# A change to a kernel

A Trainium2 kernel in raw Bass. Each change is traced through the code before it is run; then its result is given, and at the end why.

## The inputs

From the reference program:

~~~python
kernel_name = 'mk_gnn_ffn_d1_gnn_r8_36d904'
_drawn_inputs = setup_inputs
def setup_inputs(seed: int=0):
    np.random.seed(seed)
    _w = jnp.asarray
    def _rec_inputs():
        import jax
        import jax.numpy as jnp
        _gk = jax.random.key(seed)
        x = -0.0002117 + 1 * jax.random.normal(jax.random.fold_in(_gk, 1), (1250, 512), jnp.float32)
        src = jax.random.randint(jax.random.fold_in(_gk, 2), (40000,), 0, 1250, jnp.int32)
        dst = jax.random.randint(jax.random.fold_in(_gk, 3), (40000,), 0, 1250, jnp.int32)
        _o = jnp.argsort(dst, stable=True)
        src = src[_o]
        dst = dst[_o]
        return (x, src, dst)
    x, src, dst = _rec_inputs()
    def _L0_gnn_setup():
        import jax, jax.numpy as jnp
        import numpy as np
        N_NODES = 6250
        N_EDGES = 50000
        IN_DIM = 512
        OUT_DIM = 512
        key = jax.random.key(seed)
        k1, k2, k3, k4 = jax.random.split(key, 4)
        x = jax.random.normal(k1, (N_NODES, IN_DIM), dtype=jnp.float32)
        edge_index = jax.random.randint(k2, (2, N_EDGES), 0, N_NODES, dtype=jnp.int64)
        W = jax.random.normal(k3, (OUT_DIM, IN_DIM), dtype=jnp.float32) / np.sqrt(IN_DIM)
        b = jax.random.normal(k4, (OUT_DIM,), dtype=jnp.float32) * 0.01
        return {'x': x, 'edge_index': edge_index, 'W': W, 'b': b}
    _L0_gnn_all = _L0_gnn_setup()
    _L0_gnn_in = {k: v for k, v in _L0_gnn_all.items() if k in ('W', 'b')}
    del _L0_gnn_all
    def _L0_ffn_setup():
        import jax, jax.numpy as jnp
        import numpy as np
        B, T, D = (4, 1024, 512)
        E, F, CAP = (8, 256, 512)
        key = jax.random.key(seed)
        ks = jax.random.split(key, 6)
        s = 0.02
        return {'x': jax.random.normal(ks[0], (B, T, D), dtype=jnp.float32), 'Wr': jax.random.normal(ks[1], (D, E), dtype=jnp.float32) * s, 'W1': jax.random.normal(ks[2], (E, D, F), dtype=jnp.float32) * s, 'b1': jax.random.normal(ks[3], (E, F), dtype=jnp.float32) * s, 'W2': jax.random.normal(ks[4], (E, F, D), dtype=jnp.float32) * s, 'b2': jax.random.normal(ks[5], (E, D), dtype=jnp.float32) * s}
    _L0_ffn_all = _L0_ffn_setup()
    _L0_ffn_in = {k: v for k, v in _L0_ffn_all.items() if k in ('Wr', 'W1', 'b1', 'W2', 'b2')}
    del _L0_ffn_all
    return {'x': x, 'src': src, 'dst': dst, 'L0_gnn_W': _L0_gnn_in['W'], 'L0_gnn_b': _L0_gnn_in['b'], 'L0_ffn_Wr': _L0_ffn_in['Wr'], 'L0_ffn_W1': _L0_ffn_in['W1'], 'L0_ffn_b1': _L0_ffn_in['b1'], 'L0_ffn_W2': _L0_ffn_in['W2'], 'L0_ffn_b2': _L0_ffn_in['b2']}
def setup_inputs(seed=0):
    import zlib
    import numpy as np
    out = dict(_drawn_inputs(seed))
    spreads = {}
    factors = {'L0_gnn_b': 8.0,
     'L0_ffn_Wr': 8.0,
     'L0_ffn_W1': 8.0,
     'L0_ffn_b1': 52.506,
     'L0_ffn_W2': 8.0,
     'L0_ffn_b2': 64.0}
    for name, (base, spread) in spreads.items():
        noise = np.random.default_rng([zlib.crc32(name.encode()), seed]).standard_normal(out[name].shape)
        drawn = base * np.exp(spread * noise) if base else spread * noise
        out[name] = jnp.asarray(drawn.astype(out[name].dtype))
    for name, factor in factors.items():
        out[name] = (out[name] * factor).astype(out[name].dtype)
    return out
~~~

## The kernel

This version passes the check below. Parts that the changes do not touch are left out, as marked.

~~~python
from contextlib import ExitStack
import numpy as np
import concourse.bass as bass
from concourse import mybir
ALU = mybir.AluOpType
ACT = mybir.ActivationFunctionType
AX = mybir.AxisListType
F32 = mybir.dt.float32
F32R = mybir.dt.float32r
F16 = mybir.dt.float16
I32 = mybir.dt.int32
P = 128
EPS = 1e-5
ROUND = 12582912.0
def gnn_ffn(nc, x, src, dst, gnn_W, gnn_b, Wr, W1, b1, W2, b2, out):
    N, D = x.shape
    E = src.shape[0]
    NX, _, F = W1.shape
    KC = D // P
    FC = F // P
    TP = 125
    T = N // TP
    CAP = min(512, N)
    ROW = E // TP
    WIN = 10
    NW = N // WIN
    HC = 3
    SLOT = HC * P
    NCH = NW * HC
    NB = 5
    WB = NW // NB
    CB = WB * HC
    GW = 5
    KEYS = WIN + 2
    NK = T * WIN
    SETS = [(0, 3), (3, 5)]
    NROOM = 272
    NPARTS = [(0, 2 * CB), (2 * CB, NROOM), (NROOM, NCH)]
    HSCALE = 16384.0
    G16 = 16
    ROUNDS = 7
    SPLIT = [(0, 120), (120, TP)]
    NU = 5
    TG = [(0, 4), (4, 8), (8, 10)]
    assert T * TP == N and TP * ROW == E and NX * G16 == P and NW <= P and NB * WB == NW
    with ExitStack() as ctx:
        def sb(name, shape, dt):
            return ctx.enter_context(nc.sbuf_tensor(name, shape, dt))
        def sem(name):
            return ctx.enter_context(nc.semaphore(name))
        ident = sb("ident", [P, P], F32)
        ident16 = sb("ident16", [P, P], F16)
        ones = sb("ones", [P, P], F32)
        ones16 = sb("ones16", [P, P], F16)
        blk = sb("blk", [P, P], F32)
        win0 = sb("win0", [P, 1], F32)
# ... lines 57 to 64 left out
        junk = sb("junk", [P, 1], F32)
# ... lines 66 to 71 left out
        wsc = sb("wsc", [P, 8, KC], F32)
# ... lines 73 to 87 left out
        inv_bc = sb("inv_bc", [TP, D], F32)
        onesr = sb("onesr", [1, P], F32R)
        brow = sb("brow", [1, 2, D], F32R)
        base = (nc.sbuf_base + 63) // 64 * 64
        plan = {}
        def at(name, shape, dt, off):
            size = int(np.prod(shape[1:])) * (2 if dt == F16 else 4)
            plan[name] = (off, off + size)
            return nc.alloc_sbuf_tensor_at(name, shape, dt, offset=base + off)
        def end(name):
            return (plan[name][1] + 63) // 64 * 64
        AT = at("AT", [P, T, N + 6], F16, 0)
        XNh = at("XNh", [P, 2, KC, TP], F32R, 0)
        XNl = at("XNl", [P, 2, KC, TP], F32R, end("XNh"))
        WTh = at("WTh", [P, KC, D], F32R, end("XNl"))
        WTl = at("WTl", [P, KC, D], F32R, end("WTh"))
        assert end("WTl") <= end("AT")
        HB = at("HB", [TP, T, D], F32, end("AT"))
        OHM = at("OHM", [P, P, NCH], F16, end("HB"))
        OHN = at("OHN", [P, NK, NROOM], F16, end("OHM"))
# ... lines 108 to 115 left out
        ek16 = at("ek16", [NW, 2, SLOT], F16, end("ek"))
        dscale = at("dscale", [P, 2, KC, P], F32, end("ek16"))
# ... lines 118 to 137 left out
        LG = at("LG", [P, N], F32, end("Wrl"))
# ... lines 139 to 149 left out
        HG = at("HG", [P, 2, 512], F32, end("W2l0"))
        assert end("Hh") <= plan["HB"][0] and end("HG") <= plan["OHM"][0]
        Hl = at("Hl", [P, 2, FC, N], F32R, end("W2l1"))
        EX = at("EX", [P, N], F32, end("Hl"))
        GE = at("GE", [P, N], F16, end("EX"))
        U = at("U", [TP, NU, D], F32, end("GE"))
        assert end("U") <= room, (end("U"), room)
        CL = at("CL", [P, N], F16, end("Hh"))
# ... lines 158 to 163 left out
        banks = [ctx.enter_context(nc.psum_tensor(f"bank{i}", [P, 512], F32)) for i in range(3)]
        TR = banks[0:2]
        psX = ctx.enter_context(nc.psum_tensor("psX", [P, 3, 512], F32))
        psY = ctx.enter_context(nc.psum_tensor("psY", [P, 2, 512], F32))
        H = [banks[2], psY[:, 0, :]]
        O4 = [banks[0], banks[1], banks[2], psY[:, 0, :]]
        psB = psY[0:TP, 1, :]
        psS = psY[:, 1, :]
        LP = [psX[:, 2, :], psY[:, 0, :], banks[2]]
        psS16 = psS.bitcast(F16)
        AB = [psX, psY]
        s_dst = sem("s_dst")
        s_x = [sem(f"s_x{i}") for i in range(5)]
        s_W = sem("s_W")
        s_gb = sem("s_gb")
        s_ident = sem("s_ident")
        s_const = sem("s_const")
        s_link = sem("s_link")
        s_diag = sem("s_diag")
        s_rowps = sem("s_rowps")
        s_rr = sem("s_rr")
        s_grow = sem("s_grow")
        s_start = sem("s_start")
        s_gath = sem("s_gath")
        s_ek = sem("s_ek")
        s_kps = sem("s_kps")
        s_key = sem("s_key")
        s_ssq = sem("s_ssq")
        s_gbT = sem("s_gbT")
        s_babs = sem("s_babs")
        s_wroot = sem("s_wroot")
        s_wscale = sem("s_wscale")
        s_var = sem("s_var")
        s_std = sem("s_std")
        s_nmr = sem("s_nmr")
        s_xn = sem("s_xn")
        s_tr = sem("s_tr")
        s_hi = sem("s_hi")
        s_lo = sem("s_lo")
        s_bc = sem("s_bc")
        s_bcv = sem("s_bcv")
        s_h = sem("s_h")
        s_hb = sem("s_hb")
        s_pad = sem("s_pad")
        s_blk = sem("s_blk")
        s_m = sem("s_m")
        s_n = sem("s_n")
        s_set = sem("s_set")
# ... lines 212 to 279 left out
        PIECES = [(f, a, b) for a, b in ((0, 500), (500, 1000), (1000, N)) for f in range(FC)]
        TURNS = {2: {7: 0}, 3: {9: 1}, 4: {}, 5: {4: 2}, 6: {7: 3}, 7: {9: 4}, 8: {11: 5}, 10: {6: 6}}
        NP = len(PIECES)
# ... lines 283 to 325 left out
        def _(pool):
            pool.memset(ident[:], 0.0).then_inc(s_ident, 1)
            pool.memset(ones16[:], 1.0).then_inc(s_const, 1)
            pool.wait_ge(s_ident, 1)
            pool.affine_select(out=ident[:], in_=ident[:], compare_op=ALU.not_equal, fill=1.0, base=0,
                               pattern=[[-1, P]], channel_multiplier=1).then_inc(s_ident, 1)
            pool.iota(win0[:], pattern=[[0, 1]], base=0, channel_multiplier=WIN,
                      allow_small_or_imprecise_dtypes=True).then_inc(s_const, 1)
            pool.memset(ones[:], 1.0).then_inc(s_const, 1)
            pool.memset(OHM[:, TP:P, :].rearrange("p a c -> p (a c)"), 0.0).then_inc(s_pad, 1)
            pool.wait_ge(s_rr, 1)
# ... lines 337 to 345 left out
            pool.iota(rowid[:], pattern=[[0, 1]], base=0, channel_multiplier=1,
                      allow_small_or_imprecise_dtypes=True).then_inc(s_blk, 1)
            blk_v = blk[:].rearrange("p (g j) -> p g j", j=G16)
            pool.wait_ge(s_blk, 2)
# ... lines 350 to 354 left out
            for b in range(NB):
# ... lines 356 to 358 left out
                for t in (2 * b, 2 * b + 1):
                    own = AT[0:TP, t, t * TP:(t + 1) * TP]
                    pool.tensor_tensor(own, own, ident16[0:TP, 0:TP], ALU.add).then_inc(s_own, 1)
            pool.wait_ge(s_flag, 1)
            general = pool.value_load(flag[0:1, 0:1], min_val=0, max_val=1)
            with pool.If(general):
                pool.iota(iota_n[:], pattern=[[1, N]], base=0, channel_multiplier=0,
                          allow_small_or_imprecise_dtypes=True).then_inc(s_giota, 1)
            pool.wait_ge(s_counts, 1)
            pool.memset(b2z[:], 0.0).then_inc(s_b2z, 1)
            def low(to, full, high, done):
                pool.tensor_tensor(to, full, high.bitcast(F32), ALU.subtract).then_inc(done, 1)
            def low_w1(e):
                if e >= 2:
                    pool.wait_ge(s_mm1, NP * (e - 1))
                pool.wait_ge(s_w1h, e + 1)
                pool.wait_ge(s_w1n[e % 2], 16 * (e // 2 + 1))
                low(W1l[e % 2][:], W1n[:, e % 2, :, :], W1h[e % 2][:], s_w1l)
            def low_w2(e):
                if e >= 2:
                    pool.wait_ge(s_mm2, T * (e - 1))
                pool.wait_ge(s_w2h, e + 1)
                pool.wait_ge(s_w2n[e % 2], 16 * (e // 2 + 1))
                low(W2l[e % 2][:], W2n[:, e % 2, :, :], W2h[e % 2][:], s_w2l)
# ... lines 383 to 396 left out
        def _(act):
# ... lines 398 to 400 left out
            for c in range(KC):
                if c:
                    act.wait_ge(s_ssq, c)
                act.activation(Wsq[:], Wn[:, c, :], ACT.Square, accum_out=wsc[:, 0, c:c + 1]).then_inc(s_ssq, 1)
            act.wait_ge(s_ssq, KC)
            act.activation(wsc[:, 1, :], wsc[:, 0, :], ACT.Sqrt, scale=float(D)).then_inc(s_wroot, 1)
            def root(g):
                act.wait_ge(s_var, g + 1)
                act.activation(rstd[:, 1, 2 * g:2 * g + 2], rstd[:, 0, 2 * g:2 * g + 2], ACT.Sqrt).then_inc(s_std, 1)
            def norm(t):
                act.wait_ge(s_nmr, t // 2 + 1)
                act.activation(HB[:, t, :], HB[:, t, :], ACT.Identity, bias=nmr[:, t:t + 1],
                               scale=rstd[:, 2, t:t + 1]).then_inc(s_xn, 1)
            def high_w(c):
                act.wait_ge(s_tr, c + 1)
                act.activation(WTh[:, c, :], TR[c % 2][:], ACT.Copy).then_inc(s_hi, 1)
            def high_x(t):
                act.wait_ge(s_tr, KC + t + 1)
                if t >= 2:
                    act.wait_ge(s_h, t - 1)
                act.activation(XNh[:, t % 2, :, :].rearrange("p a c -> p (a c)"), TR[t % 2][:, 0:KC * TP],
                               ACT.Copy).then_inc(s_hi, 1)
            def hidden(t):
                act.wait_ge(s_h, t + 1)
                act.activation(HB[:, t, :], H[t % 2][0:TP, :], ACT.Copy).then_inc(s_hb, 1)
            for g in range(3):
                root(g)
            for c in range(KC):
                high_w(c)
            norm(0)
            norm(1)
            for t in range(T):
                high_x(t)
                if t + 2 < T:
                    norm(t + 2)
                if t < 2:
                    root(t + 3)
                if t >= 1:
                    hidden(t - 1)
            hidden(T - 1)
            for b in range(NB):
                for k, (g0, g1) in enumerate(SETS):
                    if 2 * b + k == 2 * NB - 2:
                        continue
                    act.wait_ge(s_set, 2 * b + k + 1)
                    ps = AB[k][0:TP, :, 0:GW * NK].rearrange("p g (w q d) -> p q g w d", q=T, d=WIN)
                    d0 = (b * 5 + g0) * GW * WIN
                    for q in range(T):
                        to = AT[0:TP, q, d0:d0 + (g1 - g0) * GW * WIN].rearrange("p (g w d) -> p g w d", w=GW, d=WIN)
                        last = act.activation(to, ps[:, q], ACT.Copy, accum_out=degp[:, q, 2 * b + k:2 * b + k + 1])
                    last.then_inc(s_at, 1)
            act.wait_ge(s_counts, 1)
            act.activation(dis[:, 2, :], dis[:, 1, :], ACT.Sqrt).then_inc(s_droot, 1)
            act.wait_ge(s_dis, 1)
            for t in range(T):
                act.activation(HDh[:, t, :], HB[:, t, :], ACT.Copy, scale=dis[:, 3, t:t + 1]).then_inc(s_hdh, 1)
            def high_w1(e):
                if e >= 2:
                    act.wait_ge(s_mm1, NP * (e - 1))
                elif e == 0:
                    act.wait_ge(s_hdl, T)
                else:
                    act.wait_ge(s_agg, T)
                act.wait_ge(s_w1n[e % 2], 16 * (e // 2 + 1))
                act.activation(W1h[e % 2][:], W1n[:, e % 2, :, :], ACT.Copy).then_inc(s_w1h, 1)
            def high_w2(e):
                if e >= 2:
                    act.wait_ge(s_mm2, T * (e - 1))
                act.wait_ge(s_w2n[e % 2], 16 * (e // 2 + 1))
                act.activation(W2h[e % 2][:], W2n[:, e % 2, :, :], ACT.Copy).then_inc(s_w2h, 1)
            def root2(t):
                act.wait_ge(s_var2, t + 1)
                act.activation(rs2[:, 1, t:t + 1], rs2[:, 0, t:t + 1], ACT.Sqrt).then_inc(s_std2, 1)
            def norm2(t):
                act.wait_ge(s_nmr2, t + 1)
                if t >= 2:
                    act.wait_ge(s_tr2, t - 1)
                act.activation(xn2[:, t % 2, :], X1[:, t, :], ACT.Identity, bias=rs2[:, 3, t:t + 1],
                               scale=rs2[:, 2, t:t + 1]).then_inc(s_xn2, 1)
            def high_x2(t):
                act.wait_ge(s_tr2, t + 1)
                act.activation(XTh[:, :, t * TP:(t + 1) * TP],
                               TR[t % 2][:, 0:KC * TP].rearrange("p (c n) -> p c n", c=KC), ACT.Copy).then_inc(s_hi2, 1)
            for t in range(T):
                if t >= 2:
# ... lines 486 to 531 left out
        def _(dve):
            chain = [0]
            def link(ins):
                chain[0] += 1
                ins.then_inc(s_link, 1)
                dve.wait_ge(s_link, chain[0])
            dve.wait_ge(s_ident, 2)
            link(dve.tensor_copy(ident16[:], ident[:]))
            dve.wait_ge(s_dst, 32)
            dve.tensor_scalar(diag16[:], ident16[0:TP, 0:TP], dst_e[:, 0:1], None, ALU.mult).then_inc(s_diag, 1)
            def stats(t):
                dve.wait_ge(s_x[t // 2], 32)
                link(dve.bn_stats(bn[:, t, :], HB[:, t, :]))
                link(dve.bn_aggr(mv[:, t, :], bn[:, t, :]))
            def variances(g):
                a, b = 2 * g, 2 * g + 2
                dve.tensor_scalar(rstd[:, 0, a:b], mv[:, a:b, 1], EPS, None, ALU.add).then_inc(s_var, 1)
            def scales(g):
                a, b = 2 * g, 2 * g + 2
                dve.wait_ge(s_std, g + 1)
                link(dve.reciprocal(rstd[:, 2, a:b], rstd[:, 1, a:b]))
                dve.scalar_tensor_tensor(nmr[:, a:b], mv[:, a:b, 0], -1.0, rstd[:, 2, a:b], ALU.mult,
                                         ALU.mult).then_inc(s_nmr, 1)
            dve.wait_ge(s_rowps, 1)
            dve.wait_ge(s_const, 3)
            link(dve.tensor_scalar(cmp16[0:TP, 0:TP], psS[0:TP, 0:TP], win0[0:TP, :], None, ALU.is_lt, ALU.add,
                                   accum_out=sm[0:TP, 0:1]))
            link(dve.tensor_scalar(sm[0:TP, 1:2], sm[0:TP, 0:1], -1.0, 0.0, ALU.add, ALU.max))
            dve.tensor_copy(smi[0:TP, 0:1], sm[0:TP, 1:2]).then_inc(s_rr, 1)
            for t in range(2):
                stats(t)
            variances(0)
            dve.wait_ge(s_grow, 16)
            link(dve.tensor_copy(grow16[:], grow[:]))
            link(dve.tensor_scalar(cmp16[:], grow16[:], win0[0:TP, :], None, ALU.is_lt, ALU.add,
                                   accum_out=sm[0:TP, 2:3]))
            link(dve.scalar_tensor_tensor(sm[0:TP, 3:4], sm[0:TP, 1:2], float(ROW), sm[0:TP, 2:3], ALU.mult, ALU.add))
            link(dve.tensor_scalar(sm[0:TP, 4:5], sm[0:TP, 3:4], float(E - SLOT), None, ALU.min))
            dve.tensor_copy(smi[0:NW, 1:2], sm[0:NW, 4:5]).then_inc(s_start, 1)
            dve.wait_ge(s_gbT, 1)
            link(dve.tensor_scalar(wsc[:, 2, :], psS[:, 256:256 + KC], -1.0, None, ALU.mult))
            link(dve.tensor_tensor(wsc[:, 3, :], psS[:, 256:256 + KC], wsc[:, 2, :], ALU.max))
            dve.wait_ge(s_wroot, 1)
            link(dve.scalar_tensor_tensor(wsc[:, 4, :], wsc[:, 1, :], 1e-30, wsc[:, 3, :], ALU.add, ALU.add))
            link(dve.tensor_scalar(wsc[:, 5, :], wsc[:, 4, :], 1.0 / HSCALE, None, ALU.mult))
            link(dve.reciprocal(wsc[:, 6, :], wsc[:, 5, :]))
            link(dve.scalar_tensor_tensor(wsc[:, 7, :], wsc[:, 2, :], -1.0, wsc[:, 6, :], ALU.mult, ALU.mult))
            for c in range(KC):
                dve.tensor_scalar(Wn[:, c, :], Wn[:, c, :], wsc[:, 6, c:c + 1], None, ALU.mult).then_inc(s_wscale, 1)
            for c in range(KC):
                dve.tensor_scalar(dscale[:, 0, c, :], ident[:], wsc[:, 7, c:c + 1], None, ALU.mult)
                last = dve.tensor_scalar(dscale[:, 1, c, :], ident[:], wsc[:, 5, c:c + 1], None, ALU.mult)
            last.then_inc(s_wscale, 1)
            def pair(g):
                stats(2 * g)
                stats(2 * g + 1)
                variances(g)
            pair(1)
            scales(0)
            pair(2)
            dve.wait_ge(s_gath, 32)
            link(dve.tensor_scalar(ek[:, 0, :], gd[:], win0[0:NW, :], None, ALU.subtract))
            link(dve.tensor_scalar(ek[:, 0, :], ek[:, 0, :], -1.0, float(WIN), ALU.max, ALU.min))
            link(dve.tensor_scalar(ek[:, 1, :], gs[:], 1.0 / TP, 0.5 / TP - 0.5, ALU.mult, ALU.add))
            link(dve.tensor_scalar(ek[:, 2, :], ek[:, 1, :], ROUND, -ROUND, ALU.add, ALU.add))
            dve.scalar_tensor_tensor(ek16[:, 0, :], ek[:, 2, :], -float(TP), gs[:], ALU.mult, ALU.add).then_inc(s_ek, 1)
            dve.scalar_tensor_tensor(ek16[:, 1, :], ek[:, 2, :], float(KEYS), ek[:, 0, :], ALU.mult,
                                     ALU.add).then_inc(s_ek, 1)
            def low_w(c):
                dve.wait_ge(s_hi, c + 1)
                dve.tensor_tensor(WTl[:, c, :], TR[c % 2][:], WTh[:, c, :].bitcast(F32), ALU.subtract).then_inc(s_lo, 1)
            def low_x(t):
                dve.wait_ge(s_hi, KC + t + 1)
                dve.tensor_tensor(XNl[:, t % 2, :, :].rearrange("p a c -> p (a c)"), TR[t % 2][:, 0:KC * TP],
                                  XNh[:, t % 2, :, :].rearrange("p a c -> p (a c)").bitcast(F32),
                                  ALU.subtract).then_inc(s_lo, 1)
            def bias_row():
                dve.wait_ge(s_bc, 1)
                dve.tensor_copy(onesr[:], ones[0:1, :])
                link(dve.tensor_copy(brow[:, 0, :], H[0][0:1, :]))
                dve.tensor_tensor(brow[:, 1, :], H[0][0:1, :], brow[:, 0, :].bitcast(F32),
                                  ALU.subtract).then_inc(s_bcv, 1)
                dve.tensor_copy(inv_bc[:], H[1][0:TP, :]).then_inc(s_bcv, 1)
            low_w(0)
            low_w(1)
            dve.wait_ge(s_kps, 1)
            for k, to in ((0, keyM), (1, keyN)):
                last = dve.tensor_copy(to[:, 0:NCH].rearrange("p (w h) -> p h w", h=HC),
                                       psS16[:, k * HC * (NW + 1):(k + 1) * HC * (NW + 1)].rearrange(
                                           "p (h w) -> p h w", h=HC)[:, :, 0:NW])
            link(last)
            between = {1: (low_w, 2), 4: (low_w, 3), 7: (low_x, 0), 8: (scales, 1), 9: (bias_row,), 12: (pair, 3),
                       18: (low_x, 1), 20: (scales, 2), 26: (pair, 4), 30: (scales, 3), 36: (low_x, 2), 40: (scales, 4),
                       54: (low_x, 3), 71: (low_x, 4), 88: (low_x, 5), 105: (low_x, 6), 122: (low_x, 7),
                       TP + 26: (low_x, 8), TP + 53: (low_x, 9)}
            def aside(j):
                if j in between:
                    step, *which = between[j]
                    step(*which)
            for j in range(TP):
                dve.tensor_scalar(OHM[:, j, :], keyM[:, 0:NCH], float(j), None, ALU.is_equal).then_inc(s_m, 1)
                aside(j)
            for n0, n1 in NPARTS:
                if n0 == NROOM:
                    dve.wait_ge(s_set, 4)
                for n in range(NK):
                    key = float(n // WIN * KEYS + n % WIN)
                    last = dve.tensor_scalar(OHN[:, n, n0 % NROOM:(n1 - 1) % NROOM + 1], keyN[:, n0:n1], key, None,
                                             ALU.is_equal)
                    if n0 == 0:
                        aside(TP + n)
                last.then_inc(s_n, 1)
            dve.wait_ge(s_set, 2 * NB - 1)
            ps = psX[0:TP, :, 0:GW * NK].rearrange("p g (w q d) -> p q g w d", q=T, d=WIN)
            g0, g1 = SETS[0]
            d0 = (NB - 1) * 5 * GW * WIN
            for q in range(T):
                to = AT[0:TP, q, d0:d0 + (g1 - g0) * GW * WIN].rearrange("p (g w d) -> p g w d", w=GW, d=WIN)
                last = dve.tensor_scalar(to, ps[:, q], 1.0, None, ALU.mult, ALU.add,
                                         accum_out=degp[:, q, 2 * NB - 2:2 * NB - 1])
            last.then_inc(s_at2, 1)
# ... lines 653 to 655 left out
            dve.tensor_reduce(tot[:, 0:1], dis[:, 0, :], AX.X, ALU.add).then_inc(s_tot, 1)
            link(dve.tensor_scalar(dis[:, 1, :], dis[:, 0, :], 1.0, None, ALU.add))
            dve.wait_ge(s_totps, 1)
            dve.tensor_scalar(flag[:, 0:1], psS[0:1, 0:1], float(E), None, ALU.not_equal).then_inc(s_flag, 1)
            dve.wait_ge(s_flag, 1)
            general = dve.value_load(flag[0:1, 0:1], min_val=0, max_val=1)
            with dve.If(general):
# ... lines 663 to 667 left out
                DC = N // 5
                with dve.Fori(0, T) as q:
                    dve.wait_ge(s_gsrc, q + 1)
                    dve.wait_ge(s_gmm, q * (5 * ROW // 2) + 1)
                    dve.tensor_scalar(srcq_f[:], src_f[:], iota_n[:, bass.ds(q * TP, 1)], None,
                                      ALU.subtract).then_inc(s_gsrc, 1)
                    dve.wait_ge(s_gsrc, q + 2)
                    dve.tensor_copy(junk[:, 0:1], win0[:])
                    with dve.Fori(0, 5) as d:
                        with dve.Fori(0, ROW // 2) as c:
                            step = (q * 5 + d) * (ROW // 2) + c
                            dve.wait_ge(s_gmm, step + 1)
                            for k in range(2):
                                dve.tensor_scalar(ohs[:, k, 0:TP], iota_n[:, 0:TP], srcq_f[:, bass.ds(c * 2 + k, 1)],
                                                  None, ALU.is_equal)
                                last = dve.tensor_scalar(ohd[:, k, :], iota_n[:, bass.ds(d * DC, DC)],
                                                         dst_f[:, bass.ds(c * 2 + k, 1)], None, ALU.is_equal)
                            last.then_inc(s_goh, 1)
                        group = q * 5 + d
                        dve.wait_ge(s_gmm, (group + 1) * (ROW // 2) + 1)
                        dve.tensor_copy(atp[:], psS[0:TP, 0:DC]).then_inc(s_gp, 1)
                        dve.wait_ge(s_gp, group * 2 + 1)
                        part = AT[0:TP, bass.ds(q, 1), bass.ds(d * DC, DC)].rearrange("p a n -> p (a n)")
                        part2 = AT2[0:TP, bass.ds(q, 1), bass.ds(d * DC, DC)].rearrange("p a n -> p (a n)")
                        dve.tensor_copy(part, atp[:]).then_inc(s_gp, 1)
                        dve.wait_ge(s_gp, group * 2 + 2)
                        dve.tensor_tensor(part2, atp[:], part, ALU.subtract).then_inc(s_gev, 1)
                dve.wait_ge(s_gev, 5 * T + 1)
                for t in range(T):
# ... lines 697 to 704 left out
                dve.wait_ge(s_gend, 3)
            dve.tensor_copy(junk[:, 0:1], win0[:]).then_inc(s_counts, 1)
            dve.wait_ge(s_droot, 1)
            dve.reciprocal(dis[:, 3, :], dis[:, 2, :]).then_inc(s_dis, 1)
            dve.wait_ge(s_dis, 1)
            for t in range(T):
                dve.wait_ge(s_hdh, t + 1)
                dve.scalar_tensor_tensor(HDl[:, t, :], HB[:, t, :], dis[:, 3, t:t + 1], HDh[:, t, :], ALU.mult,
                                         ALU.subtract).then_inc(s_hdl, 1)
            dve.wait_ge(s_Wr, 16)
            wide = WrN[:].unsqueeze(3).to_broadcast([P, KC, NX, G16])
            link(dve.tensor_copy(Wrh[:], wide))
            dve.tensor_tensor(Wrl[:], wide, Wrh[:].bitcast(F32), ALU.subtract).then_inc(s_wrs, 1)
            dve.wait_ge(s_blk, 2)
            link(dve.tensor_scalar(jcol[:, 1:2], rowid[:], 1.0 / G16, 0.5 / G16 - 0.5, ALU.mult, ALU.add))
# ... lines 720 to 725 left out
            def low_x2(t):
                dve.wait_ge(s_hi2, t + 1)
                to = XTl[:, :, t * TP:(t + 1) * TP]
                dve.tensor_tensor(to, TR[t % 2][:, 0:KC * TP].rearrange("p (c n) -> p c n", c=KC),
                                  XTh[:, :, t * TP:(t + 1) * TP].bitcast(F32), ALU.subtract).then_inc(s_lo2, 1)
            for t in range(T):
                dve.wait_ge(s_agg, t + 1)
# ... lines 733 to 735 left out
                tmp = xn2[:, t % 2, :]
                dve.scalar_tensor_tensor(tmp, H[t % 2][0:TP, :], 0.0, inv_bc[:], ALU.max, ALU.mult).then_inc(s_res, 1)
                dve.wait_ge(s_res, t + 1)
                link(dve.scalar_tensor_tensor(X1[:, t, :], tmp, dis[:, 3, t:t + 1], X1[:, t, :], ALU.mult, ALU.add))
                link(dve.bn_stats(bn2[:, t % 2, :], X1[:, t, :]))
                link(dve.bn_aggr(mv2[:, t, :], bn2[:, t % 2, :]))
                dve.tensor_scalar(rs2[:, 0, t:t + 1], mv2[:, t, 1:2], EPS, None, ALU.add).then_inc(s_var2, 1)
                if t >= 2:
                    low_x2(t - 2)
# ... lines 745 to 750 left out
            dve.wait_ge(s_b1T, 1)
            dve.tensor_copy(b1col[:], psS[:, 256:256 + NX * FC]).then_inc(s_b1c, 1)
            for g, (t0, t1) in enumerate(TG):
                dve.wait_ge(s_lg, g + 1)
# ... lines 755 to 759 left out
            link(dve.tensor_reduce(lows[:, 0, 0:1], mx[:, 4:4 + len(TG)], AX.X, ALU.min))
            dve.tensor_scalar(sel[:, 1:2], sel[:, 0:1], -1.0, None, ALU.mult).then_inc(s_max, 1)
            dve.tensor_tensor(sel[:, 3:4], sel[:, 0:1], lows[:, 0, 0:1], ALU.subtract)
            link(dve.scalar_tensor_tensor(sel[:, 4:5], lows[:, 0, 0:1], -1.0, sel[:, 0:1], ALU.mult, ALU.max))
# ... lines 764 to 766 left out
            for r in range(ROUNDS):
# ... lines 768 to 773 left out
                dve.wait_ge(s_m16, r + 1)
                link(dve.scalar_tensor_tensor(lows[:, r + 1, 0:1], psS[:, 300 + r:301 + r], lows[:, r, 1:2],
                                              lows[:, r, 0:1], ALU.mult, ALU.add))
            low_t, step = lows[:, ROUNDS, 0:1], lows[:, ROUNDS - 1, 1:2]
            link(dve.scalar_tensor_tensor(sel[:, 10:11], low_t, -1.0, low_t, ALU.mult, ALU.max))
            link(dve.scalar_tensor_tensor(sel[:, 11:12], sel[:, 10:11], 1.2e-7, low_t, ALU.mult, ALU.add))
            link(dve.scalar_tensor_tensor(sel[:, 6:7], step, 2.0, sel[:, 11:12], ALU.mult, ALU.add))
            link(dve.tensor_scalar(GE[:], LG[:], sel[:, 6:7], None, ALU.is_ge, ALU.add, accum_out=sel[:, 7:8]))
            link(dve.scalar_tensor_tensor(CL[:], LG[:], low_t, GE[:], ALU.is_ge, ALU.subtract))
            link(dve.tensor_scalar(sel[:, 8:9], sel[:, 7:8], -1.0, float(CAP), ALU.mult, ALU.add))
            dve.wait_ge(s_exp, 1)
# ... lines 785 to 798 left out
            for e in range(NX):
                for t in range(T):
                    n = e * T + t
                    if n < NU:
                        dve.wait_ge(s_u, n + 1)
                    else:
                        dve.wait_ge(s_mm2, n + 1)
                    if e >= 1:
# ... lines 807 to 809 left out
                    elif e == 3:
                        dve.wait_ge(s_b2a, T)
                    res = U[:, t, :] if n < NU else O4[n % 4][0:TP, :]
                    dve.scalar_tensor_tensor(X1[:, t, :], res, wtok[:, t, e:e + 1], X1[:, t, :],
                                             ALU.mult, ALU.add).then_inc(s_acc, 1)
                    if n == NU - 1:
                        dve.wait_ge(s_exh, 2)
                        dve.scalar_tensor_tensor(EXm[:], EXh[:].bitcast(F32), jm[:, 1:2], LG[:], ALU.mult, ALU.add
                                                 ).then_inc(s_exm, 1)
                    if e in (1, 2) and t % 2 == 1:
                        k = (e - 1) * T // 2 + t // 2
                        dve.wait_ge(s_b2p, k + 1)
                        dve.wait_ge(s_acc, e * T + k + 1 if k <= t else (e - 1) * T + k + 1)
                        dve.tensor_tensor(X1[:, k, :], X1[:, k, :], psB, ALU.add).then_inc(s_b2a, 1)
        @block.tensor
        def _(pe):
            pe.wait_ge(s_diag, 1)
            pe.wait_ge(s_const, 1)
            pe.matmul(psS[0:TP, 0:TP], ones16[0:TP, 0:TP], diag16[:], start=True, stop=True).then_inc(s_rowps, 1)
            pe.wait_ge(s_gb, 16)
            pe.wait_ge(s_ident, 2)
            pe.wait_ge(s_rr, 1)
            pe.transpose(psS[:, 256:256 + KC], gb4[:], ident[0:KC, 0:KC]).then_inc(s_gbT, 1)
            for c in range(KC):
                if c == 2:
                    pe.wait_ge(s_ek, 2)
                    for k in range(2):
                        for h in range(HC):
                            to = (k * HC + h) * (NW + 1)
                            last = pe.transpose(psS16[:, to:to + NW], ek16[:, k, h * P:(h + 1) * P],
                                                ident16[0:NW, 0:NW])
                    last.then_inc(s_kps, 1)
                if c >= 2:
                    pe.wait_ge(s_lo, c - 1)
                for o in range(KC):
                    pe.wait_ge(s_wscale, o + 1)
                    last = pe.transpose(TR[c % 2][:, o * P:(o + 1) * P], Wn[:, o, c * P:(c + 1) * P], ident[:])
                last.then_inc(s_tr, 1)
            pe.wait_ge(s_wscale, KC + 1)
            pe.wait_ge(s_const, 3)
            for k in range(2):
                for c in range(KC):
                    last = pe.matmul(H[k][0:TP, c * P:(c + 1) * P], ones[:, 0:TP], dscale[:, k, c, :], start=True, stop=True)
            last.then_inc(s_bc, 1)
            def turn(t):
                pe.wait_ge(s_xn, t + 1)
                pe.wait_ge(s_lo, KC + t - 1)
                for c in range(KC):
                    last = pe.transpose(TR[t % 2][:, c * TP:(c + 1) * TP], HB[:, t, c * P:(c + 1) * P],
                                        ident[0:TP, 0:TP])
                last.then_inc(s_tr, 1)
            def project(t):
                pe.wait_ge(s_lo, KC + t + 1)
                if t < 2:
                    pe.wait_ge(s_bcv, 2)
                else:
                    pe.wait_ge(s_hb, t - 1)
                for n, (a, w) in enumerate(((XNh, WTh), (XNl, WTh), (XNh, WTl))):
                    for c in range(KC):
                        last = pe.matmul(H[t % 2][0:TP, :], a[:, t % 2, c, :], w[:, c, :],
                                         start=(n == 0 and c == 0), stop=False)
                for k in range(2):
                    last = pe.matmul(H[t % 2][0:TP, :], onesr[:, 0:TP], brow[:, k, :], start=False, stop=(k == 1))
                last.then_inc(s_h, 1)
            turn(0)
            turn(1)
            for t in range(T):
                project(t)
                if t + 2 < T:
                    turn(t + 2)
            pe.wait_ge(s_m, TP)
            pe.wait_ge(s_pad, 1)
            pe.wait_ge(s_hb, T)
            for b in range(NB):
                pe.wait_ge(s_n, sum(n0 < (b + 1) * CB for n0, _ in NPARTS[:2]))
                for k, (g0, g1) in enumerate(SETS):
                    if b:
                        pe.wait_ge(s_at, 2 * b - 1 + k)
                    for g in range(g0, g1):
                        for w in range(GW):
                            for h in range(HC):
                                i = (g * GW + w) * HC + h
                                if b * CB + i == NROOM:
                                    pe.wait_ge(s_n, len(NPARTS))
                                last = pe.matmul(AB[k][:, g - g0, w * NK:(w + 1) * NK], OHM[:, :, b * CB + i],
                                                 OHN[:, :, (b * CB + i) % NROOM], start=(h == 0), stop=(h == HC - 1))
                    last.then_inc(s_set, 1)
            pe.wait_ge(s_tot, 1)
            pe.matmul(psS[0:1, 0:1], tot[:, 0:1], ones[0:TP, 0:1], start=True, stop=True).then_inc(s_totps, 1)
            pe.wait_ge(s_flag, 1)
            general = pe.value_load(flag[0:1, 0:1], min_val=0, max_val=1)
            with pe.If(general):
                DC = N // 5
                pe.matmul(psS[0:1, 0:1], tot[:, 0:1], ones[0:TP, 0:1], start=True, stop=True).then_inc(s_gmm, 1)
                with pe.Fori(0, T) as q:
                    with pe.Fori(0, 5) as d:
                        group = q * 5 + d
                        pe.wait_ge(s_gev, group + 1)
                        pe.wait_ge(s_goh, group * (ROW // 2) + 1)
                        pe.matmul(psS[0:TP, 0:DC], ohs[:, 0, 0:TP], ohd[:, 0, :], start=True, stop=False,
                                  skip_group_check=True)
                        pe.matmul(psS[0:TP, 0:DC], ohs[:, 1, 0:TP], ohd[:, 1, :], start=False, stop=False,
                                  skip_group_check=True).then_inc(s_gmm, 1)
                        with pe.Fori(1, ROW // 2) as c:
                            pe.wait_ge(s_goh, group * (ROW // 2) + c + 1)
                            pe.matmul(psS[0:TP, 0:DC], ohs[:, 0, 0:TP], ohd[:, 0, :], start=False, stop=False,
                                      skip_group_check=True)
                            pe.matmul(psS[0:TP, 0:DC], ohs[:, 1, 0:TP], ohd[:, 1, :], start=False, stop=False,
                                      skip_group_check=True).then_inc(s_gmm, 1)
            pe.wait_ge(s_counts, 1)
            pe.wait_ge(s_own, T)
            pe.wait_ge(s_b1, 16)
            pe.transpose(psS[:, 256:256 + NX * FC], b1row[:], ident[0:NX * FC, 0:NX * FC]).then_inc(s_b1T, 1)
            def aggregate(t):
                if t >= 2:
                    pe.wait_ge(s_res, t - 1)
                cols = slice(t * TP, (t + 1) * TP)
                for q in range(T):
                    for n, part in enumerate((HDh, HDl)):
                        if t == 0:
                            pe.wait_ge((s_hdh, s_hdl)[n], q + 1)
                        if q == T - 1 and n == 1:
                            with pe.If(general):
                                for q2 in range(T):
                                    for part2 in (HDh, HDl):
                                        pe.matmul(H[t % 2][0:TP, :], AT2[0:TP, q2, cols], part2[:, q2, :], start=False,
                                                  stop=False, skip_group_check=True)
                        last = pe.matmul(H[t % 2][0:TP, :], AT[0:TP, q, cols], part[:, q, :],
                                         start=(q == 0 and n == 0), stop=(q == T - 1 and n == 1))
                last.then_inc(s_agg, 1)
            def turn2(t):
                pe.wait_ge(s_xn2, t + 1)
                if t >= 2:
                    pe.wait_ge(s_lo2, t - 1)
                for c in range(KC):
                    last = pe.transpose(TR[t % 2][:, c * TP:(c + 1) * TP], xn2[:, t % 2, c * P:(c + 1) * P],
                                        ident[0:TP, 0:TP])
                last.then_inc(s_tr2, 1)
            def logits(g):
                t0, t1 = TG[g]
                pe.wait_ge(s_lo2, t1)
                pe.wait_ge(s_wrs, 1)
                if g:
                    pe.wait_ge(s_res, T)
                cols = slice(t0 * TP, t1 * TP)
                for n, (w, a) in enumerate(((Wrh, XTh), (Wrl, XTh), (Wrh, XTl))):
                    for c in range(KC):
                        last = pe.matmul(LP[g][:, 0:(t1 - t0) * TP], w[:, c, :, :].rearrange("p e j -> p (e j)"),
                                         a[:, c, cols], start=(n == 0 and c == 0), stop=(n == 2 and c == KC - 1))
                last.then_inc(s_lgp, 1)
# ... lines 960 to 978 left out
            def hidden_layer(e):
                pe.wait_ge(s_w1l, e + 1)
                for i in range(NP):
                    hidden_piece(e, i)
# ... lines 983 to 992 left out
            def output_layer(e, t0=0, t1=T):
                pe.wait_ge(s_w2l, e + 1)
                pe.wait_ge(s_hl, NP * (e + 1))
                for t in range(t0, t1):
# ... lines 997 to 1009 left out
                    if e in (1, 2) and t % 2 == 1:
# ... lines 1011 to 1014 left out
                        else:
                            pe.wait_ge(s_b2a, k)
                        pe.matmul(psB, EXm[:, k * TP:(k + 1) * TP], b2m[:], start=True, stop=True).then_inc(s_b2p, 1)
            pe.wait_ge(s_blk, 4)
            for n in range(1, 2 * NP):
# ... lines 1020 to 1034 left out
_INS = ['x', 'src', 'dst', 'L0_gnn_W', 'L0_gnn_b', 'L0_ffn_Wr', 'L0_ffn_W1', 'L0_ffn_b1', 'L0_ffn_W2', 'L0_ffn_b2']
def kernel(**inputs):
    import concourse.bacc as _bacc
    from concourse.bass_utils import run_bass_kernel_spmd as _run
    nc = _bacc.Bacc("TRN2", target_bir_lowering=False, num_devices=1)
    arrays, args = {}, []
    for name in _INS:
        a = np.ascontiguousarray(inputs[name])
        arrays[f"in_{name}"] = a
        args.append(nc.dram_tensor(f"in_{name}", a.shape, mybir.dt.from_np(a.dtype), kind="ExternalInput").ap())
    args.append(nc.dram_tensor("out", inputs["x"].shape, F32, kind="ExternalOutput").ap())
    gnn_ffn(nc, *args)
    return _run(nc, [arrays], core_ids=[0]).results[0]["out"]
~~~

## The check

Each version is built for the chip and then run in the instruction-level simulator with its race detector on. The run must end, and the outputs must be finite and agree with the reference within bounds. A version can fail by a data race, a semaphore race, a deadlock, NaN or inf, wrong values, a read of memory that it has not written, or a refusal by the build. The simulator fills memory that was never written with NaN and refuses most reads of bytes that still belong to an earlier tile.

## Change 1, to the kernel above

~~~diff
--- before.py
+++ after.py
@@ -187,6 +187,7 @@
         s_gath = sem("s_gath")
         s_ek = sem("s_ek")
         s_kps = sem("s_kps")
+        s_kps_read = sem("s_kps_read")
         s_key = sem("s_key")
         s_ssq = sem("s_ssq")
         s_gbT = sem("s_gbT")
@@ -423,18 +424,20 @@
             def hidden(t):
                 act.wait_ge(s_h, t + 1)
                 act.activation(HB[:, t, :], H[t % 2][0:TP, :], ACT.Copy).then_inc(s_hb, 1)
-            for g in range(3):
-                root(g)
-            for c in range(KC):
-                high_w(c)
+            root(0)
+            high_w(0)
+            high_w(1)
             norm(0)
             norm(1)
+            high_w(2)
+            high_w(3)
+            root(1)
             for t in range(T):
                 high_x(t)
                 if t + 2 < T:
                     norm(t + 2)
-                if t < 2:
-                    root(t + 3)
+                if t < 3:
+                    root(t + 2)
                 if t >= 1:
                     hidden(t - 1)
             hidden(T - 1)
@@ -578,17 +581,17 @@
             link(dve.scalar_tensor_tensor(wsc[:, 7, :], wsc[:, 2, :], -1.0, wsc[:, 6, :], ALU.mult, ALU.mult))
             for c in range(KC):
                 dve.tensor_scalar(Wn[:, c, :], Wn[:, c, :], wsc[:, 6, c:c + 1], None, ALU.mult).then_inc(s_wscale, 1)
-            for c in range(KC):
-                dve.tensor_scalar(dscale[:, 0, c, :], ident[:], wsc[:, 7, c:c + 1], None, ALU.mult)
-                last = dve.tensor_scalar(dscale[:, 1, c, :], ident[:], wsc[:, 5, c:c + 1], None, ALU.mult)
-            last.then_inc(s_wscale, 1)
             def pair(g):
                 stats(2 * g)
                 stats(2 * g + 1)
                 variances(g)
+            def low_w(c):
+                dve.wait_ge(s_hi, c + 1)
+                dve.tensor_tensor(WTl[:, c, :], TR[c % 2][:], WTh[:, c, :].bitcast(F32), ALU.subtract).then_inc(s_lo, 1)
+            low_w(0)
+            scales(0)
+            low_w(1)
             pair(1)
-            scales(0)
-            pair(2)
             dve.wait_ge(s_gath, 32)
             link(dve.tensor_scalar(ek[:, 0, :], gd[:], win0[0:NW, :], None, ALU.subtract))
             link(dve.tensor_scalar(ek[:, 0, :], ek[:, 0, :], -1.0, float(WIN), ALU.max, ALU.min))
@@ -597,33 +600,38 @@
             dve.scalar_tensor_tensor(ek16[:, 0, :], ek[:, 2, :], -float(TP), gs[:], ALU.mult, ALU.add).then_inc(s_ek, 1)
             dve.scalar_tensor_tensor(ek16[:, 1, :], ek[:, 2, :], float(KEYS), ek[:, 0, :], ALU.mult,
                                      ALU.add).then_inc(s_ek, 1)
-            def low_w(c):
-                dve.wait_ge(s_hi, c + 1)
-                dve.tensor_tensor(WTl[:, c, :], TR[c % 2][:], WTh[:, c, :].bitcast(F32), ALU.subtract).then_inc(s_lo, 1)
             def low_x(t):
                 dve.wait_ge(s_hi, KC + t + 1)
                 dve.tensor_tensor(XNl[:, t % 2, :, :].rearrange("p a c -> p (a c)"), TR[t % 2][:, 0:KC * TP],
                                   XNh[:, t % 2, :, :].rearrange("p a c -> p (a c)").bitcast(F32),
                                   ALU.subtract).then_inc(s_lo, 1)
             def bias_row():
+                dve.tensor_copy(onesr[:], ones[0:1, :]).then_inc(s_bcv, 1)
                 dve.wait_ge(s_bc, 1)
-                dve.tensor_copy(onesr[:], ones[0:1, :])
-                link(dve.tensor_copy(brow[:, 0, :], H[0][0:1, :]))
-                dve.tensor_tensor(brow[:, 1, :], H[0][0:1, :], brow[:, 0, :].bitcast(F32),
+                link(dve.tensor_copy(brow[:, 0, :], psS[0:1, :]))
+                dve.tensor_tensor(brow[:, 1, :], psS[0:1, :], brow[:, 0, :].bitcast(F32),
                                   ALU.subtract).then_inc(s_bcv, 1)
-                dve.tensor_copy(inv_bc[:], H[1][0:TP, :]).then_inc(s_bcv, 1)
-            low_w(0)
-            low_w(1)
+            def inverse_row():
+                dve.wait_ge(s_bc, 2)
+                dve.tensor_copy(inv_bc[:], psS[0:TP, :])
+            low_w(2)
+            low_w(3)
             dve.wait_ge(s_kps, 1)
             for k, to in ((0, keyM), (1, keyN)):
                 last = dve.tensor_copy(to[:, 0:NCH].rearrange("p (w h) -> p h w", h=HC),
                                        psS16[:, k * HC * (NW + 1):(k + 1) * HC * (NW + 1)].rearrange(
                                            "p (h w) -> p h w", h=HC)[:, :, 0:NW])
             link(last)
-            between = {1: (low_w, 2), 4: (low_w, 3), 7: (low_x, 0), 8: (scales, 1), 9: (bias_row,), 12: (pair, 3),
-                       18: (low_x, 1), 20: (scales, 2), 26: (pair, 4), 30: (scales, 3), 36: (low_x, 2), 40: (scales, 4),
-                       54: (low_x, 3), 71: (low_x, 4), 88: (low_x, 5), 105: (low_x, 6), 122: (low_x, 7),
-                       TP + 26: (low_x, 8), TP + 53: (low_x, 9)}
+            junk_col = dve.tensor_copy(junk[:, 0:1], win0[:])
+            junk_col.then_inc(s_kps_read, 1)
+            for c in range(KC):
+                dve.tensor_scalar(dscale[:, 0, c, :], ident[:], wsc[:, 7, c:c + 1], None, ALU.mult)
+                last = dve.tensor_scalar(dscale[:, 1, c, :], ident[:], wsc[:, 5, c:c + 1], None, ALU.mult)
+            last.then_inc(s_wscale, 1)
+            between = {1: (low_x, 0), 3: (scales, 1), 6: (pair, 2), 9: (bias_row,), 13: (low_x, 1), 18: (pair, 3),
+                       24: (scales, 2), 26: (inverse_row,), 28: (pair, 4), 30: (scales, 3), 36: (low_x, 2),
+                       40: (scales, 4), 54: (low_x, 3), 71: (low_x, 4), 88: (low_x, 5), 105: (low_x, 6),
+                       122: (low_x, 7), TP + 26: (low_x, 8), TP + 53: (low_x, 9)}
             def aside(j):
                 if j in between:
                     step, *which = between[j]
@@ -831,26 +839,19 @@
             pe.wait_ge(s_rr, 1)
             pe.transpose(psS[:, 256:256 + KC], gb4[:], ident[0:KC, 0:KC]).then_inc(s_gbT, 1)
             for c in range(KC):
-                if c == 2:
-                    pe.wait_ge(s_ek, 2)
-                    for k in range(2):
-                        for h in range(HC):
-                            to = (k * HC + h) * (NW + 1)
-                            last = pe.transpose(psS16[:, to:to + NW], ek16[:, k, h * P:(h + 1) * P],
-                                                ident16[0:NW, 0:NW])
-                    last.then_inc(s_kps, 1)
                 if c >= 2:
                     pe.wait_ge(s_lo, c - 1)
                 for o in range(KC):
                     pe.wait_ge(s_wscale, o + 1)
                     last = pe.transpose(TR[c % 2][:, o * P:(o + 1) * P], Wn[:, o, c * P:(c + 1) * P], ident[:])
                 last.then_inc(s_tr, 1)
-            pe.wait_ge(s_wscale, KC + 1)
-            pe.wait_ge(s_const, 3)
-            for k in range(2):
+            def rows(k):
+                pe.wait_ge(s_wscale, KC + 1)
+                pe.wait_ge(s_const, 3)
+                pe.wait_ge((s_kps_read, s_bcv)[k], (1, 2)[k])
                 for c in range(KC):
-                    last = pe.matmul(H[k][0:TP, c * P:(c + 1) * P], ones[:, 0:TP], dscale[:, k, c, :], start=True, stop=True)
-            last.then_inc(s_bc, 1)
+                    last = pe.matmul(psS[0:TP, c * P:(c + 1) * P], ones[:, 0:TP], dscale[:, k, c, :], start=True, stop=True)
+                last.then_inc(s_bc, 1)
             def turn(t):
                 pe.wait_ge(s_xn, t + 1)
                 pe.wait_ge(s_lo, KC + t - 1)
@@ -860,21 +861,30 @@
                 last.then_inc(s_tr, 1)
             def project(t):
                 pe.wait_ge(s_lo, KC + t + 1)
-                if t < 2:
-                    pe.wait_ge(s_bcv, 2)
-                else:
+                if t >= 2:
                     pe.wait_ge(s_hb, t - 1)
                 for n, (a, w) in enumerate(((XNh, WTh), (XNl, WTh), (XNh, WTl))):
                     for c in range(KC):
                         last = pe.matmul(H[t % 2][0:TP, :], a[:, t % 2, c, :], w[:, c, :],
                                          start=(n == 0 and c == 0), stop=False)
+                if t == 0:
+                    pe.wait_ge(s_bcv, 2)
                 for k in range(2):
                     last = pe.matmul(H[t % 2][0:TP, :], onesr[:, 0:TP], brow[:, k, :], start=False, stop=(k == 1))
                 last.then_inc(s_h, 1)
+            pe.wait_ge(s_ek, 2)
+            for k in range(2):
+                for h in range(HC):
+                    to = (k * HC + h) * (NW + 1)
+                    last = pe.transpose(psS16[:, to:to + NW], ek16[:, k, h * P:(h + 1) * P], ident16[0:NW, 0:NW])
+            last.then_inc(s_kps, 1)
             turn(0)
             turn(1)
+            rows(0)
             for t in range(T):
                 project(t)
+                if t == 0:
+                    rows(1)
                 if t + 2 < T:
                     turn(t + 2)
             pe.wait_ge(s_m, TP)
~~~

### Trace

1. Hunks in order.
- A new semaphore `s_kps_read`.
- ACT: the order of `root`, `high_w` and `norm` changes. `root(0)` comes first, `norm(0)` and `norm(1)` sit between the `high_w` calls, `root(1)` precedes the t loop, and `root(t + 2)` runs for t < 3.
- DVE: the `dscale` writes move to after the key copies. `low_w` moves up, and `scales(0)` and `pair(1)` are interleaved with it.
- DVE: `bias_row` now reads `psS` instead of `H[0]`. `onesr` gives the first `s_bcv`. `inverse_row` is new and reads `psS`. `low_w(2)` and `low_w(3)` precede the key copies. A junk copy raises `s_kps_read`. `between` is rewritten.
- PE: the key transposes move behind the W transposes. `rows(k)` writes `psS`. `project` waits on `s_bcv` in the middle of its accumulation.

2. ACT counts. `s_std` rises through root(0), root(1), then root(2), root(3), root(4) at t = 0, 1, 2. Does `scales(g)`, waiting on `s_std >= g + 1`, still mean its own group? The order 0..4 is kept, so yes. `s_hi` counts high_w 0..3 and then high_x 0.., which matches `low_w`'s c + 1 and `low_x`'s KC + t + 1.

3. First stretch, looking for a cycle.
- DVE runs `variances(0)`, giving s_var 1, then scales Wn, giving s_wscale 4, then waits in `low_w(0)` for s_hi 1.
- PE transposes c = 0 and 1 without any s_lo wait, giving s_tr 1 and 2.
- ACT's `root(0)` needs s_var 1, which is already given. `high_w(0)` and `high_w(1)` follow.
- DVE finishes `low_w(0)` (s_lo 1). `scales(0)` needs s_std 1, which is given, and raises s_nmr 1. `low_w(1)` gives s_lo 2.
- ACT's `norm(0)` and `norm(1)` need s_nmr 1 and pass. `high_w(2)` needs s_tr 3, for which PE waits on s_lo 1. `high_w(3)` needs s_tr 4, after s_lo 2. No cycle appears here.

4. Key transposes. PE waits `s_ek` 2 after c = 3. DVE gives it after `pair(1)` and the `s_gath` wait, and none of those depends on PE past c = 3. DVE then runs low_w(2) and low_w(3) (s_lo 3, 4) and waits s_kps 1, which PE issues before `turn(0)`. `ACT.root(1)` needs s_var 2 from `pair(1)`, which is earlier on DVE. Closed.

5. Can the transposes overwrite live `psS` data? They fill six blocks of 126 fp16, 756 in all, or fp32 columns 0 to 377, covering the gb columns 256 to 259. DVE reads those into wsc 2 and 3 through `link`, well before `s_ek`. The rowps columns are read before `s_rr`. Ordered.

6. `rows(0)` overwrites the key bits in `psS`. It waits `(s_kps_read, s_bcv)[k], (1, 2)[k]`, that is s_kps_read 1. Both key copies precede the junk copy on DVE, and `link(last)` waits for the second. The page on VectorE describes a strict FIFO whose next operation waits for the pipe to empty, so the first copy is finished by then too. `junk` is a separate `sb`, and `win0` was awaited by `s_const` 3. The wait on s_wscale KC + 1 = 5 covers `dscale`, whose single increment is on the last of eight writes; four Wn writes supply the other 4. DVE reaches those writes with nothing more from PE. Closed.

7. Shapes of `rows`: the stationary operand is `ones[:, 0:TP]`, K 128 and M 125, and the moving operand is 128 columns. Four pieces fill 512 fp32, exactly one bank. Each is a complete start/stop group on its own columns. The PSUM page of the Trainium skill says a first matmul clears bits over the bank, not data, so earlier pieces survive.

8. `bias_row` at j = 9 waits s_bc 1. PE reaches `rows(0)` after turn(0) (s_xn 1, s_lo 3) and turn(1) (s_xn 2, s_lo 4), all given before the OHM loop. `low_x(0)` at j = 1 needs s_hi 5, from high_x(0) after turn(0). `scales(1)` at j = 3 needs s_std 2 from root(1), which precedes high_x(0). The DVE operands are one PSUM input and one SBUF input, which is legal.

9. Does `s_bcv` 2 still mean that `brow` and `onesr` are both there? The increments are now `onesr` (1) and `brow[:, 1, :]` (2), with `brow[:, 0, :]` linked in between. Value 2 implies all three. `project(0)` waits for it in the open group on `H[0]` = banks[2]; nothing else writes that bank meanwhile, and DVE reads psY bank 1. Later projects follow on the same PE queue.

10. `rows(1)` after `project(0)` waits s_bcv 2: the last DVE read of the bias in `psS` is the instruction that gives it. The overwrite is ordered. `inverse_row` at j = 26 waits s_bc 2. PE gets there once low_x(0) gave s_lo 5 and bias_row ran at j = 9, so DVE is not blocked.

11. `inverse_row` has no increment. Could PE overwrite `psS` under it? The next PE write to that bank is `AB[1]`, psY, in the set loop, behind `pe.wait_ge(s_m, TP)`. The increments for j = 27 to 124 come later on the same DVE queue, so 125 is not reached before the read is done. `inv_bc` has its first printed reader on DVE, after many linked waits. Closed by `s_m`.

12. The middle of the pipeline.
- ACT at t = 0: norm(2) needs s_nmr 2, scales(1) at j = 3; root(2) needs s_var 3, pair(2) at j = 6.
- ACT at t = 1: high_x(1) needs turn(1); norm(3) needs s_nmr 2; root(3) needs s_var 4, pair(3) at j = 18; hidden(0) needs s_h 1.
- DVE j = 13 needs s_hi 6, behind root(2), given at j = 6. j = 24 needs s_std 3. j = 30 needs s_std 4, whose s_var came at j = 18.
- DVE j = 36 needs s_hi 7: high_x(2) comes after hidden(0) and turn(2). turn(2) needs s_xn 3 and s_lo 5. Met.
- ACT at t = 2: norm(4) needs s_nmr 3 (j = 24), root(4) s_var 5 (j = 28), before j = 40 waits s_std 5. hidden(1) needs project(1), s_lo 6 from j = 13.

13. The tail. norm(6) and norm(7) need s_nmr 4 from j = 30, and norm(8) and norm(9) need 5 from j = 40. low_x(8) and low_x(9) keep their places in the OHN loop. `turn(0)` and `turn(1)` overwrite TR behind s_lo 3 and 4, the last readers `low_w(2)` and `low_w(3)`.

14. Overlays: `dscale` begins at `end("ek16")`, so its later write misses the key tiles. Which later tiles cover `dscale`, and whether any omitted line waits on `s_bc` or `s_bcv`, is left out. The printed readers of `inv_bc` and `dscale` are served.

15. Weighing: no cycle, short count or unordered access was found. The riskiest access is the unincremented `inverse_row` read of `psS` against the set matmuls, closed by `pe.wait_ge(s_m, TP)`. The forecast is a pass, with a small reserve for the omitted overlays.

Verdict before the run: it passes the check (chance of passing: 88 in 100).

### Result

The version passed the check.

## Why change 1 passed

A near version deadlocked:

~~~text
DeadlockException: Deadlock detected!
simulate(): machine quiescent with 57 timeline(s) still parked — deadlock:
  core 0 I-1183: parked on SemWait { wait: SyncWait { sync_type: semaphore, id: 131, ant_name: Some("s_hi"), wait_mode: sem_ge_imm, wait_value: Some(5), wait_reg: None }, receive_overhead_ns: 7 }
  core 0 I-127: parked on SemWait { wait: SyncWait { sync_type: semaphore, id: 156, ant_name: Some("s_counts"), wait_mode: sem_ge_imm, wait_value: Some(1), wait_reg: None }, receive_overhead_ns: 0 }
[cut]
~~~

From that version to this one:

~~~diff
--- before.py
+++ after.py
@@ -433,11 +433,10 @@
             high_w(3)
             root(1)
-            root(2)
             for t in range(T):
                 high_x(t)
                 if t + 2 < T:
                     norm(t + 2)
-                if t < 2:
-                    root(t + 3)
+                if t < 3:
+                    root(t + 2)
                 if t >= 1:
                     hidden(t - 1)
@@ -630,5 +629,5 @@
                 last = dve.tensor_scalar(dscale[:, 1, c, :], ident[:], wsc[:, 5, c:c + 1], None, ALU.mult)
             last.then_inc(s_wscale, 1)
-            between = {1: (low_x, 0), 6: (pair, 2), 8: (low_x, 1), 10: (bias_row,), 14: (scales, 1), 18: (pair, 3),
+            between = {1: (low_x, 0), 3: (scales, 1), 6: (pair, 2), 9: (bias_row,), 13: (low_x, 1), 18: (pair, 3),
                        24: (scales, 2), 26: (inverse_row,), 28: (pair, 4), 30: (scales, 3), 36: (low_x, 2),
                        40: (scales, 4), 54: (low_x, 3), 71: (low_x, 4), 88: (low_x, 5), 105: (low_x, 6),
~~~

The place most easily broken is the ring between ACT and DVE. ACT's in-order stream mixes `root`, `norm` and `high_x`; DVE's mixes `scales`, `pair` and `low_x`, and each waits on the other.

Before the loop, the highest s_var that ACT waits for is now 2, from `pair(1)`, so `high_x(0)` can raise s_hi to 5 for `low_x(0)` at j = 1. `scales(1)` at j = 3 then serves `norm(2)`, `pair(2)` at j = 6 serves `root(2)`, and `low_x(1)` waits for s_hi 6 only at j = 13.

The near version put `root(2)` before the loop. It waits for s_var 3, which `pair(2)` gives at j = 6, while DVE stands at j = 1 in `low_x(0)`, waiting for s_hi 5 from the `high_x(0)` behind `root(2)`. The message prints `s_hi`, wait_value 5; its engine is not named, likely DVE. The `s_counts` wait is likely downstream.

A second ring lay behind it (not run): `low_x(1)` at j = 8 needs `high_x(1)`, behind `norm(2)`, which needs `scales(1)` at j = 14. Both hunks were needed. The rule comes from the code: a wait cannot be met by work queued behind it on its own engine, or behind what that wait feeds.

The trace in hindsight. The forecast was right. Step 12, with step 8, decided it: they place s_nmr 2 at j = 3, s_var 3 at j = 6 and s_hi 6 at j = 13, counts on which two of the near version's rings turn; the recount agrees.

Step 6 is false in "The page on VectorE describes a strict FIFO": the FIFO is stated on the PSUM and TensorE pages. The VectorE page says that a next operation which is not held starts earlier, so the claim that it waits for the pipe to empty is too wide. What stands in the code is the queue order and `link(last)`.

Step 14 rests on left-out lines for the places of `keyM` and `keyN`, for the tiles over `dscale` and for unseen waits; that `dscale` begins after `ek16` does not by itself show that it misses the key tiles. The pass settles these only for the simulator; nothing on the chip was run.

To carry over. When waits are reordered in two engines' in-order streams that feed each other, walk both streams together with semaphore values, and check that each producer stands ahead of the first wait that transitively needs it.
